# A change to a kernel

A Trainium2 kernel in raw Bass. Each change is traced through the code before it is run; then its result is given, and at the end why.

## The inputs

From the reference program:

~~~python
kernel_name = 'mk_decoder_preln_d4_seqx_r8_2d96be'
~~~

The reference program's inputs, by name, type and shape:

~~~text
x: float32 [4, 256, 256]
ctx_1024: float32 [4, 256, 128]
L0_attn_Wq: float32 [256, 256]
L0_attn_bq: float32 [256]
L0_attn_Wk: float32 [64, 256]
L0_attn_bk: float32 [64]
L0_attn_Wv: float32 [64, 256]
L0_attn_bv: float32 [64]
L0_attn_Wo: float32 [256, 256]
L0_attn_bo: float32 [256]
L0_xattn_in_proj_w: float32 [256, 128]
L0_xattn_conv_w: float32 [256, 1, 4]
L0_xattn_conv_b: float32 [256]
L0_xattn_x_proj_w: float32 [40, 256]
L0_xattn_dt_proj_w: float32 [256, 8]
L0_xattn_dt_proj_b: float32 [256]
L0_xattn_A_log: float32 [256, 16]
L0_xattn_D: float32 [256]
L0_ffn_ln1_w: float32 [256]
L0_ffn_wq: float32 [256, 2048]
L0_ffn_wk: float32 [256, 512]
L0_ffn_wv: float32 [256, 512]
L0_ffn_wo: float32 [2048, 256]
L0_ffn_ln2_w: float32 [256]
L0_ffn_gate_w: float32 [256, 8]
L0_ffn_w1: float32 [8, 256, 1024]
L0_ffn_w2: float32 [8, 1024, 256]
L0_ffn_w3: float32 [8, 256, 1024]
L1_attn_Wq: float32 [256, 256]
L1_attn_bq: float32 [256]
L1_attn_Wk: float32 [256, 256]
L1_attn_bk: float32 [256]
L1_attn_Wv: float32 [256, 256]
L1_attn_bv: float32 [256]
L1_attn_convq_w: float32 [256, 1, 3]
L1_attn_convq_b: float32 [256]
L1_attn_convk_w: float32 [256, 1, 3]
L1_attn_convk_b: float32 [256]
L1_attn_ssm_kernel: float32 [256, 256]
L1_attn_D_skip: float32 [256]
L1_attn_Wo: float32 [256, 256]
L1_attn_bo: float32 [256]
L1_xattn_in_proj_w: float32 [256, 128]
L1_xattn_conv_w: float32 [256, 4]
L1_xattn_conv_b: float32 [256]
L1_xattn_x_proj_w: float32 [40, 256]
L1_xattn_dt_proj_w: float32 [256, 8]
L1_xattn_dt_proj_b: float32 [256]
L1_xattn_A_log: float32 [256, 16]
L1_xattn_D: float32 [256]
L1_ffn_w_gating: float32 [2, 256, 1024]
L1_ffn_w_linear: float32 [1024, 256]
L2_attn_wq: float32 [512, 256]
L2_attn_wk: float32 [128, 256]
L2_attn_wv: float32 [64, 256]
L2_attn_wo: float32 [256, 256]
L2_attn_lambda_q1: float32 [8]
L2_attn_lambda_k1: float32 [8]
L2_attn_lambda_q2: float32 [8]
L2_attn_lambda_k2: float32 [8]
L2_xattn_Wq: float32 [256, 2048]
L2_xattn_Wk: float32 [128, 2048]
L2_xattn_Wv: float32 [128, 2048]
L2_xattn_Wo: float32 [2048, 256]
L2_xattn_gq: float32 [128]
L2_xattn_gk: float32 [128]
L2_ffn_ln1_w: float32 [256]
L2_ffn_ln2_w: float32 [256]
L2_ffn_kv_d_w: float32 [256, 64]
L2_ffn_q_d_w: float32 [256, 64]
L2_ffn_k_u_w: float32 [64, 128]
L2_ffn_v_u_w: float32 [64, 256]
L2_ffn_q_u_w: float32 [64, 128]
L2_ffn_rope_k_w: float32 [256, 128]
L2_ffn_rope_q_w: float32 [64, 128]
L2_ffn_o_w: float32 [256, 256]
L2_ffn_sh_gate: float32 [256, 128]
L2_ffn_sh_up: float32 [256, 128]
L2_ffn_sh_down: float32 [128, 256]
L2_ffn_r_gate: float32 [7, 256, 128]
L2_ffn_r_up: float32 [7, 256, 128]
L2_ffn_r_down: float32 [7, 128, 256]
L2_ffn_router_w: float32 [256, 7]
L2_ffn_router_b: float32 [7]
L3_attn_q_w: float32 [256, 256]
L3_attn_k_w: float32 [16, 256]
L3_attn_v_w: float32 [16, 256]
L3_attn_o_w: float32 [256, 256]
L3_xattn_Wq: float32 [128, 128]
L3_xattn_bq: float32 [128]
L3_xattn_Wk: float32 [128, 128]
L3_xattn_bk: float32 [128]
L3_ffn_gate_w: float32 [256, 768]
L3_ffn_up_w: float32 [256, 768]
L3_ffn_down_w: float32 [768, 256]
L3_ffn_gate_scale: float32 [768]
L3_ffn_up_scale: float32 [768]
L3_ffn_down_scale: float32 [256]
~~~

## The kernel

This version passes the check below. Parts that the changes do not touch are left out, as marked.

~~~python
import math
from contextlib import ExitStack
import numpy as np
import concourse.bass as bass
from concourse import mybir
F32 = mybir.dt.float32
F32R = mybir.dt.float32r
BF16 = mybir.dt.bfloat16
U32 = mybir.dt.uint32
I32 = mybir.dt.int32
ALU = mybir.AluOpType
ACT = mybir.ActivationFunctionType
AX = mybir.AxisListType
P = 128
NB = 4
S = 256
D = 256
# ... lines 18 to 24 left out
def nc_constants():
# ... lines 26 to 32 left out
    half = 1.0 / 10000.0 ** (np.arange(0, 8, 2, dtype=np.float32) / 8)
    ang = (np.arange(S, dtype=np.float32)[:, None] * half[None, :].astype(np.float32)).astype(np.float32)
# ... lines 35 to 46 left out
LAYOUT = {
    "l0a": [("wqkv", P, (2, 384)), ("wo", P, (2, 256)), ("bqkv", 1, (384,)), ("bo", 1, (256,))],
    "ssm": [("inp", P, (256,)), ("cw", P, (2, 4)), ("cb", P, (2,)), ("xw", P, (2, 40)), ("dtw", 8, (256,)), ("dtb", P, (2,)), ("alog", P, (2, 16)), ("dsk", P, (2,))],
# ... lines 50 to 64 left out
def pack_inputs(inp):
# ... lines 66 to 79 left out
    def ssm(p):
        return pk("ssm", dict(inp=g[p + "in_proj_w"].T, cw=kt(g[p + "conv_w"].reshape(256, 4)), cb=col(g[p + "conv_b"]),
                              xw=kt(g[p + "x_proj_w"].T), dtw=g[p + "dt_proj_w"].T,
                              dtb=col(g[p + "dt_proj_b"]), alog=kt(g[p + "A_log"]), dsk=col(g[p + "D"])))
# ... lines 84 to 136 left out
    def tick(self):
        self.sent += self.step
        return self.h, self.step
    def __call__(self, n):
        return self.h, self.base + n * self.step
    def now(self):
        return self.h, self.sent
class Kern:
# ... lines 145 to 155 left out
        self.cos = self.kf[:, 128:144].rearrange("p (q d) -> p q d", q=2)
        self.sin = self.kf[:, 144:160].rearrange("p (q d) -> p q d", q=2)
        self.ones = self.kf[:, 160:288]
        self.rank = self.kf[:, 288:352].rearrange("p (t e) -> p t e", t=NT)
        self.identb = self.kb[:, 0:128]
        self.mask_qk = self.kb[:, 128:256]
        self.mask_kq = self.kb[:, 256:384]
        self.onesb = self.kb[:, 384:512]
        self.ident_swap = self.kb[:, 512:640]
        self.mask_swap = self.kb[:, 640:768]
        self.w = {}
        self.scratch = {n: nc.dram_tensor("scratch_" + n, (NBLK * BLOCK, D), F32, kind="Internal").ap() for n in ("rows", "results")}
        self.bc_rows = nc.dram_tensor("scratch_bc", (32, TOK), F32, kind="Internal").ap()
    def sig(self, name, step=1):
        if name not in self.sigs:
            self.sigs[name] = Sig(self.nc, self.ctx, name, step)
        return self.sigs[name]
    def warm(self, bank, n):
        for _ in range(n):
            self.pe.matmul(bank, self.identb, self.kb[:, 0:512], start=True, stop=True)
    def barrier(self):
        self.nc.all_engine_barrier()
        for s in self.sigs.values():
            s.base = s.sent
    def buffers(self, cx, tag):
        def sb(name, shape, dt=F32):
            return cx.enter_context(self.nc.sbuf_tensor(tag + name, shape, dt))
        return sb
    def load(self, name, dst, src):
        self.sp.dma_start(dst, src).then_inc(*self.sig("ld_" + name, 16).tick())
    def loaded(self, name):
        return self.sigs["ld_" + name].now()
    def weights(self, stage, kind, dst=None, cx=None):
        total = sum(int(np.prod(s)) for _, _, s in LAYOUT[kind])
        t = dst if dst is not None else (cx or self.ctx).enter_context(self.nc.sbuf_tensor("w_" + stage, [P, total], F32))
        self.load(stage, t[:, 0:total], self.dram["w_" + stage])
        at, views = 0, {}
        for name, rows, shape in LAYOUT[kind]:
            n = int(np.prod(shape))
            v = t[0:rows, at:at + n]
            if len(shape) == 2:
                v = v.rearrange("p (a b) -> p a b", a=shape[0])
            views[name] = v
            at += n
        self.w[stage] = views
def start(k, cx):
    k.sel = k.buffers(cx, "")("sel", [P, 16, P], BF16)
    k.load("x", k.x[:, :, :], k.dram["x"])
    k.load("kf", k.kf[:, :], k.dram["k_f32"])
    k.load("ctx", k.ctxT[:, :], k.dram["ctxT"])
    k.weights("l0x", "ssm", cx=cx)
    k.weights("l0a", "l0a", cx=cx)
# ... lines 208 to 214 stand in the diff
    dve.wait_ge(*k.loaded("kf"))
    dve.tensor_copy(k.kb[:, 0:128], k.ident)
    dve.tensor_copy(k.kb[:, 128:384], k.kf[:, 368:624])
    dve.memset(k.kb[:, 384:512], 1.0)
    dve.tensor_copy(k.kb[:, 512:768], k.kf[:, 624:880])
    pool.wait_ge(*k.loaded("kf"))
    pool.tensor_copy(k.sel[:, :, :], k.kf[:, 352:368].unsqueeze(2).to_broadcast([P, 16, P]))
    dve.wait_ge(*k.loaded("x"))
class Norm:
    def __init__(self, k, cx, tag, dst, src):
        sb = k.buffers(cx, tag)
        self.k, self.dst, self.src = k, dst, src
        self.st, self.mv, self.r = sb("st", [P, NT, 6]), sb("mv", [P, NT, 2]), sb("r", [P, NT])
    def dve(self, rms, nth=1, half=False):
        k, dve, v = self.k, self.k.dve, self.k.sig("v")
        st, mv, r, dst, src = self.st, self.mv, self.r, self.dst, self.src
        ms, sq, xn = k.sig("mean_square"), k.sig("root"), k.sig("normed")
        for i in range(NT):
            dve.bn_stats(st[:, i, :], src[:, i, :]).then_inc(*v.tick())
        dve.wait_ge(*v.now())
        for i in range(NT):
            dve.bn_aggr(mv[:, i, :], st[:, i, :]).then_inc(*v.tick())
        dve.wait_ge(*v.now())
        if rms:
            dve.tensor_tensor(r[:, :], mv[:, :, 0], mv[:, :, 0], ALU.mult).then_inc(*v.tick())
            dve.wait_ge(*v.now())
            dve.tensor_tensor(r[:, :], r[:, :], mv[:, :, 1], ALU.add).then_inc(*v.tick())
            dve.wait_ge(*v.now())
            dve.tensor_scalar(r[:, :], r[:, :], EPS, None, ALU.add).then_inc(*ms.tick())
        else:
            dve.tensor_scalar(r[:, :], mv[:, :, 1], EPS, None, ALU.add).then_inc(*ms.tick())
        dve.wait_ge(*sq(nth))
        dve.reciprocal(r[:, :], r[:, :]).then_inc(*v.tick())
        dve.wait_ge(*v.now())
        if half:
            dve.tensor_scalar(r[:, :], r[:, :], 0.5, None, ALU.mult).then_inc(*v.tick())
            dve.wait_ge(*v.now())
        for i in range(NT):
            if rms:
                dve.tensor_scalar(dst[:, i, :], src[:, i, :], r[:, i:i + 1], None, ALU.mult).then_inc(*xn.tick())
            else:
                dve.tensor_scalar(dst[:, i, :], src[:, i, :], mv[:, i, 0:1], r[:, i:i + 1],
                                  ALU.subtract, ALU.mult).then_inc(*xn.tick())
    def act(self, nth=1):
        self.k.act.wait_ge(*self.k.sig("mean_square")(nth))
        self.k.act.activation(self.r[:, :], self.r[:, :], ACT.Sqrt).then_inc(*self.k.sig("root").tick())
QUARTERS = ((0, 0), (0, 4), (1, 0), (1, 4))
class Turned:
    def __init__(self, k, dst, src, scale=None):
        self.k, self.dst, self.src, self.scale = k, dst, src, scale
    def pe(self, ready):
        k, tp = self.k, self.k.sig("turned")
# ... lines 267 to 294 left out
def rope_dve(k, s, o, heads, half, off=0):
    dve, v = k.dve, k.sig("v")
    def tab(t, lo, n):
        return t[:, half, lo:lo + n].unsqueeze(1).to_broadcast([P, heads, n])
# ... lines 299 to 332 left out
class Scan:
    def __init__(self, k, cx, tag, wname):
        sb = k.buffers(cx, tag)
        self.k, self.tag, self.wname = k, tag, wname
        self.dt, self.du, self.y = sb("dt", [P, 2, NB, S]), sb("du", [P, 2, NB, S]), sb("y", [P, 2, NB, S])
        self.An = sb("A", [P, 2, 16])
        self.bs = [sb("bst", [P, NB, S], BF16), sb("cst", [P, NB, S], BF16)]
    def prepare(self):
        k, tag, N, PAD = self.k, self.tag, 16, 3
        pe, act, dve, pool = k.pe, k.act, k.dve, k.pool
        w, dt, du, y, An, bs = k.w[self.wname], self.dt, self.du, self.y, self.An, self.bs
        v, pv = k.sig("v"), k.sig("pool_chain")
        cleared, in_ps, in_sb = k.sig("cleared"), k.sig("inner_ps"), k.sig("inner_sb")
        conv, ex, u_ok = k.sig("conv"), k.sig("conv_act"), k.sig("u_ready")
        low_ps, low_sb, bc_ps, bc_out = k.sig("low_ps"), k.sig("low_sb"), k.sig("bc_ps"), k.sig("bc_out")
        dt_ps, dt_in, dt_ln = k.sig("dt_ps"), k.sig("dt_in"), k.sig("dt_ln")
        with ExitStack() as cx:
            sb = k.buffers(cx, tag)
            u, xp = sb("u", [P, 2, NB, S]), sb("xp", [P, 2, NB, PAD + S])
            t1, t2 = sb("t1", [P, 2, NB, S]), sb("t2", [P, 2, NB, S])
            wr, low = sb("wr", [P, 2, 2, 96]), sb("low", [8, TOK])
            uf = u[:, :, :, :].rearrange("p c b s -> p c (b s)")
            halves = (slice(0, HALF), slice(HALF, TOK))
            BC = [(hf, z) for hf in range(2) for z in range(2)]
            def at_pool():
                pool.wait_ge(*k.loaded(self.wname))
                pool.memset(xp[:, :, :, 0:PAD], 0.0).then_inc(*cleared.tick())
                pool.memset(bs[0][:, :, :], 0.0).then_inc(*cleared.tick())
                pool.memset(bs[1][:, :, :], 0.0).then_inc(*cleared.tick())
                pool.memset(wr[:, :, :, :], 0.0).then_inc(*pv.tick())
                pool.wait_ge(*pv.now())
                for r in range(3):
                    pool.tensor_copy(wr[:, :, 0, 32 * r:32 * r + N], w["xw"][:, :, 8:24]).then_inc(*cleared.tick())
                    pool.tensor_copy(wr[:, :, 1, 32 * r:32 * r + N], w["xw"][:, :, 24:40]).then_inc(*cleared.tick())
            def at_pe():
                pe.wait_ge(*k.loaded(self.wname))
                pe.wait_ge(*k.loaded("ctx"))
                for d in range(2):
                    for hf in range(2):
                        pe.matmul(k.ps[:, 2 * d + hf, :], w["inp"][:, d * P:(d + 1) * P], k.ctxT[:, halves[hf]],
                                  start=True, stop=True).then_inc(*in_ps.tick())
                pe.wait_ge(*u_ok(2))
                pe.wait_ge(*cleared(9))
                for hf in range(2):
                    for c in range(2):
                        last = pe.matmul(k.ps[0:8, 4 + hf, :], w["xw"][:, c, 0:8], uf[:, c, halves[hf]], start=c == 0, stop=c == 1)
                    last.then_inc(*low_ps.tick())
                for i, (hf, z) in enumerate(BC):
                    for c in range(2):
                        last = pe.matmul(k.ps[0:96, (6 + i) % 8, :], wr[:, c, z, :], uf[:, c, halves[hf]], start=c == 0, stop=c == 1)
                    last.then_inc(*bc_ps.tick())
                for d in range(2):
                    for hf in range(2):
                        pe.wait_ge(*low_sb(hf + 1))
                        pe.matmul(k.ps[:, 2 + 2 * d + hf, :], w["dtw"][:, d * P:(d + 1) * P], low[:, halves[hf]],
                                  start=True, stop=True).then_inc(*dt_ps.tick())
            def at_act():
                act.wait_ge(*k.loaded(self.wname))
                act.activation(An[:, :, :], w["alog"], ACT.Exp).then_inc(*k.sig("a_exp").tick())
                for d in range(2):
                    for hf in range(2):
                        act.wait_ge(*in_ps(2 * d + hf + 1))
                        act.copy(xp[:, d, 2 * hf:2 * hf + 2, PAD:PAD + S],
                                 k.ps[:, 2 * d + hf, :].rearrange("p (b s) -> p b s", s=S)).then_inc(*in_sb.tick())
                for d in range(2):
                    act.wait_ge(*conv(d + 1))
                    act.activation(t2[:, d], t1[:, d], ACT.Exp, scale=-1.0).then_inc(*ex.tick())
                for hf in range(2):
                    act.wait_ge(*low_ps(hf + 1))
                    act.copy(low[:, halves[hf]], k.ps[0:8, 4 + hf, :]).then_inc(*low_sb.tick())
                ac = k.sig("a_chain")
                for d in range(2):
                    for hf in range(2):
                        x = dt[:, d].rearrange("p b s -> p (b s)")[:, halves[hf]]
                        tf = xp[:, d].rearrange("p b s -> p (b s)")[:, halves[hf]]
                        act.wait_ge(*dt_in(2 * d + hf + 1))
                        act.activation(x, tf, ACT.Abs).then_inc(*ac.tick())
                        act.wait_ge(*ac.now())
                        act.activation(x, x, ACT.Exp, scale=-1.0).then_inc(*ac.tick())
                        act.wait_ge(*ac.now())
                        act.activation(x, x, ACT.Ln, bias=1.0).then_inc(*dt_ln.tick())
            def at_dve():
                dve.wait_ge(*k.sig("a_exp")(1))
                dve.tensor_scalar(An[:, :, :], An[:, :, :], -1.0, None, ALU.mult).then_inc(*v.tick())
                dve.wait_ge(*cleared(9))
                for d in range(2):
                    dve.wait_ge(*in_sb(2 * d + 2))
                    dve.tensor_scalar(t1[:, d], xp[:, d, :, PAD:PAD + S], w["cw"][:, d, 3:4], w["cb"][:, d:d + 1], ALU.mult, ALU.add).then_inc(*v.tick())
                    for j in range(3):
                        dve.wait_ge(*v.now())
                        dve.scalar_tensor_tensor(t1[:, d], xp[:, d, :, j:j + S], w["cw"][:, d, j:j + 1], t1[:, d],
                                                 ALU.mult, ALU.add).then_inc(*(v if j < 2 else conv).tick())
                for d in range(2):
                    dve.wait_ge(*ex(d + 1))
                    dve.tensor_scalar(t2[:, d], t2[:, d], 1.0, None, ALU.add).then_inc(*v.tick())
                    dve.wait_ge(*v.now())
                    dve.reciprocal(t2[:, d], t2[:, d]).then_inc(*v.tick())
                    dve.wait_ge(*v.now())
                    dve.tensor_tensor(u[:, d], t1[:, d], t2[:, d], ALU.mult).then_inc(*u_ok.tick())
                dve.wait_ge(*u_ok(2))
                for i, (hf, z) in enumerate(BC):
                    ps = k.ps[0:96, (6 + i) % 8, :]
                    hb, mb = t1[0:96, z, 0, :].bitcast(BF16), t1[0:96, z, 1, :].bitcast(BF16)
                    r1 = t2[0:96, z, 0:2, :].rearrange("p a b -> p (a b)")
                    out = bs[z][:, :, :].rearrange("p b s -> p (b s)")[:, halves[hf]]
                    dve.wait_ge(*bc_ps(i + 1))
                    dve.tensor_copy(hb, ps).then_inc(*v.tick())
                    dve.wait_ge(*v.now())
                    dve.tensor_tensor(r1, ps, hb, ALU.subtract).then_inc(*v.tick())
                    dve.tensor_copy(out[0:16], hb[0:16])
                    dve.wait_ge(*v.now())
                    dve.tensor_copy(mb, r1).then_inc(*v.tick())
                    dve.wait_ge(*v.now())
                    dve.tensor_copy(out[32:48], mb[32:48])
                    dve.tensor_tensor(r1, r1, mb, ALU.subtract).then_inc(*v.tick())
                    dve.wait_ge(*v.now())
                    dve.tensor_copy(out[64:80], r1[64:80]).then_inc(*bc_out.tick())
                    dve.wait_ge(*bc_out(i + 1))
                for d in range(2):
                    dve.tensor_scalar(y[:, d], u[:, d], w["dsk"][:, d:d + 1], None, ALU.mult)
                    for hf in range(2):
                        tf = xp[:, d].rearrange("p b s -> p (b s)")[:, halves[hf]]
                        dve.wait_ge(*dt_ps(2 * d + hf + 1))
                        dve.tensor_scalar(tf, k.ps[:, 2 + 2 * d + hf, :], w["dtb"][:, d:d + 1], None, ALU.add).then_inc(*dt_in.tick())
                for d in range(2):
                    for hf in range(2):
                        x = dt[:, d].rearrange("p b s -> p (b s)")[:, halves[hf]]
                        tf = xp[:, d].rearrange("p b s -> p (b s)")[:, halves[hf]]
                        dve.wait_ge(*dt_ln(2 * d + hf + 1))
                        dve.scalar_tensor_tensor(x, tf, 0.0, x, ALU.max, ALU.add).then_inc(*v.tick())
                    dve.wait_ge(*v.now())
                    dve.tensor_tensor(du[:, d], dt[:, d], u[:, d], ALU.mult).then_inc(*v.tick())
            at_pool()
            at_pe()
            at_act()
            at_dve()
            k.barrier()
    def steps(self, cx, banks):
        k, sb = self.k, self.k.buffers(cx, self.tag)
        self.b_bank, self.c_bank, self.one = banks[0], banks[-1], len(banks) == 1
        self.dA, self.dBu, self.h, self.hc = (sb(n, [P, 2, 2, S]) for n in ("dA", "dBu", "h", "hc"))
        self.b_ps, self.c_ps, self.decay = k.sig("scan_b"), k.sig("scan_c"), k.sig("scan_decay")
        self.drive, self.state, self.seen, self.summed = k.sig("scan_drive"), k.sig("scan_state"), k.sig("scan_seen"), k.sig("scan_sum")
        k.dve.memset(self.dA[:, :, :, 0:1], 0.0).then_inc(*k.sig("v").tick())
        k.act.wait_ge(*k.sig("v").now())
    def row(self, t, d):
        return t[:, d].rearrange("p b s -> p (b s)")
    def pe_b(self, i):
        k, n, hf = self.k, i // 2, i % 2
        if i:
            k.pe.wait_ge(*self.drive(2 * i))
            if self.one:
                k.pe.wait_ge(*self.seen(2 * i))
        k.pe.matmul(self.b_bank, self.sel_row(n), self.bs[0][:, 2 * hf:2 * hf + 2, :].rearrange("p b s -> p (b s)"),
                    start=True, stop=True).then_inc(*self.b_ps.tick())
    def pe_c(self, i):
        k, n, hf = self.k, i // 2, i % 2
        if self.one:
            k.pe.wait_ge(*self.drive(2 * i + 2))
        elif i:
            k.pe.wait_ge(*self.seen(2 * i))
# ... lines 494 to 497 left out
    def act(self, i):
        k, n, bb = self.k, i // 2, slice(2 * (i % 2), 2 * (i % 2) + 2)
        for d in range(2):
            if i:
                k.act.wait_ge(*self.state(2 * (i - 1) + d + 1))
            k.act.activation(self.dA[:, d, :, 1:S], self.dt[:, d, bb, 1:S], ACT.Exp, scale=self.An[:, d, n:n + 1]).then_inc(*self.decay.tick())
    def dve_drive(self, i):
        k, bb = self.k, slice(2 * (i % 2), 2 * (i % 2) + 2)
        k.dve.wait_ge(*self.b_ps(i + 1))
        for d in range(2):
            k.dve.tensor_tensor(self.row(self.dBu, d), self.du[:, d, bb].rearrange("p b s -> p (b s)"), self.b_bank, ALU.mult).then_inc(*self.drive.tick())
    def dve_scan(self, i):
        k = self.k
        for d in range(2):
            k.dve.wait_ge(*self.decay(2 * i + d + 1))
            k.dve.wait_ge(*self.drive(2 * i + d + 1))
            k.dve.tensor_tensor_scan(self.row(self.h, d), self.row(self.dA, d), self.row(self.dBu, d), 0.0, ALU.mult, ALU.add).then_inc(*self.state.tick())
    def dve_seen(self, i):
        k = self.k
        k.dve.wait_ge(*self.c_ps(i + 1))
        for d in range(2):
            if i:
                k.dve.wait_ge(*self.summed(2 * (i - 1) + d + 1))
            k.dve.wait_ge(*self.state(2 * i + d + 1))
            k.dve.tensor_tensor(self.row(self.hc, d), self.row(self.h, d), self.c_bank, ALU.mult).then_inc(*self.seen.tick())
    def pool(self, i):
        k, bb = self.k, slice(2 * (i % 2), 2 * (i % 2) + 2)
        for d in range(2):
            yd = self.y[:, d, bb].rearrange("p b s -> p (b s)")
            k.pool.wait_ge(*self.seen(2 * i + d + 1))
            if i > 1:
                k.pool.wait_ge(*self.summed(2 * (i - 2) + d + 1))
            k.pool.tensor_tensor(yd, yd, self.row(self.hc, d), ALU.add).then_inc(*self.summed.tick())
def finish(k, tag, y):
    pe, act, dve, ps = k.pe, k.act, k.dve, k.ps
    halved, tanh, gated, back, v = k.sig("normed"), k.sig("gate"), k.sig("gated"), k.sig("scan_back"), k.sig("v")
    with ExitStack() as cx:
        sb = k.buffers(cx, tag)
        z, g = sb("z", [P, NT, D]), sb("g", [P, NT, D])
        norm = Norm(k, cx, tag, z, k.x)
        def at_act():
            norm.act()
            for b in range(NB):
                act.wait_ge(*halved(2 * b + 2))
                act.activation(g[:, 2 * b:2 * b + 2, :], z[:, 2 * b:2 * b + 2, :], ACT.Tanh).then_inc(*tanh.tick())
        def at_dve():
            norm.dve(False, half=True)
            for b in range(NB):
                gb, zb = g[:, 2 * b:2 * b + 2, :], z[:, 2 * b:2 * b + 2, :]
                dve.wait_ge(*tanh(b + 1))
                dve.scalar_tensor_tensor(gb, gb, 1.0, zb, ALU.add, ALU.mult).then_inc(*v.tick())
            dve.wait_ge(*v.now())
            for b in range(NB):
                dve.tensor_tensor(y[:, :, b, :], y[:, :, b, :], g[:, 2 * b:2 * b + 2, :], ALU.mult).then_inc(*gated.tick())
            for b in range(NB):
                xv = k.x[:, 2 * b:2 * b + 2, :].rearrange("p a b -> p (a b)")
                dve.wait_ge(*back(b + 1))
                dve.tensor_tensor(xv, xv, ps[:, b, :], ALU.add)
        def at_pe():
            for b in range(NB):
                pe.wait_ge(*gated(b + 1))
                for lt in range(2):
                    for d in range(2):
                        last = pe.transpose(ps[:, b, (lt * 2 + d) * P:(lt * 2 + d + 1) * P], y[:, d, b, lt * P:(lt + 1) * P], k.ident)
                last.then_inc(*back.tick())
        at_act()
        at_dve()
        at_pe()
        k.barrier()
class Ssm:
    STEPS, RING = 32, 3
    def __init__(self, k, cx, tag, wname):
        sb = k.buffers(cx, tag)
        self.k, self.tag, self.wname, self.w = k, tag, wname, k.w[wname]
        self.dt, self.du, self.y = sb("dt", [P, 2, NB, S]), sb("du", [P, 2, NB, S]), sb("y", [P, 2, NB, S])
        self.An, self.low = sb("A", [P, 2, 16]), sb("low", [40, TOK])
        self.cleared, self.in_ps, self.in_sb = k.sig("cleared"), k.sig("inner_ps"), k.sig("inner_sb")
        self.conv, self.tanh, self.u_ok = k.sig("conv"), k.sig("conv_act"), k.sig("u_ready")
        self.low_ps, self.low_sb, self.bc_out = k.sig("low_ps"), k.sig("low_sb"), k.sig("blk0", 16)
        self.dt_ps, self.dt_in, self.dt_ln = k.sig("dt_ps"), k.sig("dt_in"), k.sig("dt_ln")
        self.a_exp = k.sig("a_exp")
    def buffers(self, cx):
        sb = self.k.buffers(cx, self.tag)
        self.xp, self.u, self.th = sb("xp", [P, 2, NB, 3 + S]), sb("u", [P, 2, NB, S]), sb("th", [P, 2, NB, S])
        self.cwh, self.cbh = sb("cwh", [P, 2, 4]), sb("cbh", [P, 2])
    def pool_pads(self):
        self.k.pool.memset(self.xp[:, :, :, 0:3], 0.0).then_inc(*self.cleared.tick())
    def pe_inner(self, banks):
        k, w = self.k, self.w
        k.pe.wait_ge(*k.loaded(self.wname))
        k.pe.wait_ge(*k.loaded("ctx"))
        for d in range(2):
            for hf in range(2):
                k.pe.matmul(banks[2 * d + hf], w["inp"][:, d * P:(d + 1) * P], k.ctxT[:, hf * HALF:(hf + 1) * HALF],
                            start=True, stop=True).then_inc(*self.in_ps.tick())
    def act_inner(self, banks):
        k = self.k
        for d in range(2):
            for hf in range(2):
                k.act.wait_ge(*self.in_ps(2 * d + hf + 1))
                k.act.copy(self.xp[:, d, 2 * hf:2 * hf + 2, 3:3 + S], banks[2 * d + hf].rearrange("p (b s) -> p b s", s=S)).then_inc(*self.in_sb.tick())
    def dve_conv(self):
        k, w, v, dve = self.k, self.w, self.k.sig("v"), self.k.dve
        dve.wait_ge(*k.loaded(self.wname))
        dve.tensor_scalar(self.cwh[:, :, :], w["cw"], 0.5, None, ALU.mult).then_inc(*v.tick())
        dve.tensor_scalar(self.cbh[:, :], w["cb"], 0.5, None, ALU.mult).then_inc(*v.tick())
        dve.wait_ge(*v.now())
        dve.wait_ge(*self.cleared(1))
        for d in range(2):
            dve.wait_ge(*self.in_sb(2 * d + 2))
            dve.tensor_scalar(self.u[:, d], self.xp[:, d, :, 3:3 + S], self.cwh[:, d, 3:4], self.cbh[:, d:d + 1], ALU.mult, ALU.add).then_inc(*v.tick())
        for j in range(3):
            at = v.sent
            for d in range(2):
                dve.wait_ge(v.h, at - 1 + d)
                dve.scalar_tensor_tensor(self.u[:, d], self.xp[:, d, :, j:j + S], self.cwh[:, d, j:j + 1], self.u[:, d],
                                         ALU.mult, ALU.add).then_inc(*(v if j < 2 else self.conv).tick())
    def act_tanh(self):
        for d in range(2):
            self.k.act.wait_ge(*self.conv(d + 1))
            self.k.act.activation(self.th[:, d], self.u[:, d], ACT.Tanh).then_inc(*self.tanh.tick())
    def dve_u(self):
        for d in range(2):
            self.k.dve.wait_ge(*self.tanh(d + 1))
            self.k.dve.scalar_tensor_tensor(self.u[:, d], self.th[:, d], 1.0, self.u[:, d], ALU.add, ALU.mult).then_inc(*self.u_ok.tick())
    def pe_low(self, banks):
        k, uf = self.k, self.u[:, :, :, :].rearrange("p c b s -> p c (b s)")
        k.pe.wait_ge(*self.u_ok(2))
        for hf in range(2):
            for c in range(2):
                last = k.pe.matmul(banks[hf][0:40, :], self.w["xw"][:, c, :], uf[:, c, hf * HALF:(hf + 1) * HALF], start=c == 0, stop=c == 1)
            last.then_inc(*self.low_ps.tick())
    def act_low(self, banks):
        for hf in range(2):
            self.k.act.wait_ge(*self.low_ps(hf + 1))
            self.k.act.copy(self.low[:, hf * HALF:(hf + 1) * HALF], banks[hf][0:40, :]).then_inc(*self.low_sb.tick())
    def sp_rows(self):
        self.k.sp.wait_ge(*self.low_sb(2))
        self.k.sp.dma_start(self.k.bc_rows, self.low[8:40, :]).then_inc(*self.bc_out.tick())
    def pe_dt(self, banks):
        for d in range(2):
            for hf in range(2):
                self.k.pe.wait_ge(*self.low_sb(hf + 1))
                last = self.k.pe.matmul(banks[d][:, hf, :], self.w["dtw"][:, d * P:(d + 1) * P], self.low[0:8, hf * HALF:(hf + 1) * HALF],
                                        start=True, stop=True)
            last.then_inc(*self.dt_ps.tick())
    def dve_dt(self, banks):
        for d in range(2):
            t = self.th[:, d].rearrange("p (h b) s -> p h (b s)", h=2)
            self.k.dve.wait_ge(*self.dt_ps(d + 1))
            self.k.dve.tensor_scalar(t, banks[d], self.w["dtb"][:, d:d + 1], None, ALU.add).then_inc(*self.dt_in.tick())
    def act_dt(self):
        act, ac = self.k.act, self.k.sig("a_chain")
        at = ac.sent
        for d in range(2):
            act.wait_ge(*self.dt_in(d + 1))
            act.activation(self.dt[:, d], self.th[:, d], ACT.Abs).then_inc(*ac.tick())
        for d in range(2):
            act.wait_ge(ac.h, at + d + 1)
            act.activation(self.dt[:, d], self.dt[:, d], ACT.Exp, scale=-1.0).then_inc(*ac.tick())
        for d in range(2):
            act.wait_ge(ac.h, at + d + 3)
            act.activation(self.dt[:, d], self.dt[:, d], ACT.Ln, bias=1.0).then_inc(*self.dt_ln.tick())
    def dve_du(self):
        dve, v = self.k.dve, self.k.sig("v")
        at = v.sent
        for d in range(2):
            dve.wait_ge(*self.dt_ln(d + 1))
            dve.scalar_tensor_tensor(self.dt[:, d], self.th[:, d], 0.0, self.dt[:, d], ALU.max, ALU.add).then_inc(*v.tick())
        for d in range(2):
            dve.wait_ge(v.h, at + d + 1)
            dve.tensor_tensor(self.du[:, d], self.dt[:, d], self.u[:, d], ALU.mult).then_inc(*v.tick())
    def dve_y(self):
        for d in range(2):
            self.k.dve.wait_ge(*self.u_ok(d + 1))
            self.k.dve.tensor_scalar(self.y[:, d], self.u[:, d], self.w["dsk"][:, d:d + 1], None, ALU.mult)
    def act_a(self):
        self.k.act.wait_ge(*self.k.loaded(self.wname))
        self.k.act.activation(self.An[:, :, :], self.w["alog"], ACT.Exp).then_inc(*self.a_exp.tick())
    def dve_a(self):
        self.k.dve.wait_ge(*self.a_exp(1))
        self.k.dve.tensor_scalar(self.An[:, :, :], self.An[:, :, :], -1.0, None, ALU.mult)
    def steps(self, cx):
        k, sb = self.k, self.k.buffers(cx, self.tag)
        self.bc = sb("bc", [P, self.RING, 2, HALF])
# ... lines 683 to 689 stand in the diff
        return t.rearrange("p b s -> p (b s)")
    def half(self, i):
        return slice(2 * (i % 2), 2 * (i % 2) + 2)
    def sp(self, g):
        k, (i, r) = self.k, (g // 3 + 2, g % 3)
        for i in ([0, 1] if g == 0 else [i] if r == 2 and i < self.STEPS else []):
            n, hf = i // 2, i % 2
            if i == 0:
                k.sp.wait_ge(*self.bc_out.now())
            if i >= self.RING:
                k.sp.wait_ge(*self.drive(2 * (i - self.RING) + 2))
                k.sp.wait_ge(*self.seen(2 * (i - self.RING) + 2))
            src = k.bc_rows.rearrange("(z n) t -> n z t", z=2)[n:n + 1, :, hf * HALF:(hf + 1) * HALF]
            k.sp.dma_start(self.bc[:, i % self.RING, :, :], src.to_broadcast([P, 2, HALF])).then_inc(*self.fetched[i % self.RING].tick())
    def act(self, g):
        k, (i, r) = self.k, divmod(g, 3)
        if r == 0 and i < self.STEPS:
            for d in range(2):
                if i >= 2:
                    k.act.wait_ge(*self.state(2 * (i - 2) + d + 1))
                k.act.activation(self.dA[:, i % 2, d, :, 1:S], self.dt[:, d, self.half(i), 1:S], ACT.Exp,
                                 scale=self.An[:, d, i // 2:i // 2 + 1]).then_inc(*self.decay.tick())
    def dve(self, g):
        k, (i, r) = self.k, (g // 3 - 1, g % 3)
        if r == 0 and 0 <= i < self.STEPS:
            for d in range(2):
                k.dve.wait_ge(*self.decay(2 * i + d + 1))
                k.dve.wait_ge(*self.drive(2 * i + d + 1))
                if i:
                    k.dve.wait_ge(*self.seen(2 * (i - 1) + d + 1))
                k.dve.tensor_tensor_scan(self.row(self.h[:, d]), self.row(self.dA[:, i % 2, d]), self.row(self.dBu[:, i % 2, d]), 0.0,
                                         ALU.mult, ALU.add).then_inc(*self.state.tick())
        if r == 1 and 0 <= i < self.STEPS:
# ... lines 723 to 729 stand in the diff
        if r == 0 and i < self.STEPS:
            k.pool.wait_ge(*self.fetched[i % self.RING](i // self.RING + 1))
            for d in range(2):
                if i >= 2:
                    k.pool.wait_ge(*self.state(2 * (i - 2) + d + 1))
                k.pool.tensor_tensor(self.row(self.dBu[:, i % 2, d]), self.row(self.du[:, d, self.half(i)]), self.bc[:, i % self.RING, 0, :],
# ... lines 736 to 747 stand in the diff
        self.R = 32 if 3 * hd + 2 <= 32 else 64
        self.PAR = P // self.R
        self.NJ = H // self.PAR
        self.KS = max(KV, self.PAR)
        self.KJ = self.KS // self.PAR
        self.shared = self.KJ < self.NJ
        self.octets = [(m, half) for m in range(self.NJ // 4) for half in range(self.PAR // 2)]
        self.parts = [(0, 0), (0, 1), (1, None)] if causal else [(0, 0), (0, 1), (1, 0), (1, 1)]
        self.units = [(j, half) for j in range(self.NJ) for half in range(self.PAR // 2)]
    def rows(self, par, n):
        return slice(self.R * par, self.R * par + n)
    def kj(self, j):
        return j * self.KJ // self.NJ
    def value(self, j, par):
        return self.kj(j) * self.PAR + par if self.KV >= self.PAR else 0
def small_attention(k, tag, hs, q, kk, vv, o, scan=None):
    pe, act, dve, pool, sp, ps = k.pe, k.act, k.dve, k.pool, k.sp, k.ps
    hd, R, PAR, NJ, KJ, KS, NB2, causal = hs.hd, hs.R, hs.PAR, hs.NJ, hs.KJ, hs.KS, hs.NB2, hs.causal
    H, K, NO, SPO, NU, NB_ = hs.H, 3 * hs.hd, len(hs.octets), len(hs.parts), len(hs.units), 3 if hs.causal else 2
    NC, LEAD = NO * SPO, 3 if PAR == 4 else 2
    scale = 1.0 / math.sqrt(hd)
    turns = [("k", x, min(4, KJ - x)) for x in range(0, KJ, 4)] + [("q", x, 4) for x in range(0, NJ, 4)]
    NT_ = len(turns)
    cleared, hi_ok, lo_ok, dup_ok = k.sig("cleared"), k.sig("head_hi"), k.sig("head_lo"), k.sig("spread")
    turned, t_sb = k.sig("stack_turned"), k.sig("stack_act")
    unit_ps, unit_max, joined, max_turned, max_taken = k.sig("unit_ps"), k.sig("unit_max"), k.sig("max_joined"), k.sig("max_turned"), k.sig("max_taken")
    rows = k.sig("max_rows", 16)
    scored, weighed, product, copied, backed, normed = k.sig("scored"), k.sig("weighed"), k.sig("product"), k.sig("out_copied"), k.sig("out_back"), k.sig("out_normed")
    vc = k.sig("v")
    def turns_at(s):
        return [i for i in range(NT_) if min(LEAD + i * max(1, (NC - 1 - LEAD) // NT_), NC - 1) == s]
    def units_at(s):
        return [u for u in range(NU) if u * (NC - 2) // NU == s]
    def octet_at(n, lag):
        O, r = divmod(n - lag - SPO, SPO)
        return [O] if r == 0 and 0 <= O < NB2 * NO else []
    STEPS = [divmod(i, NC) for i in range((NB2 + 2) * NC + LEAD)]
    TAIL = range(NB2 * NC, NB2 * NC + 4)
    uses, place = [], {}
    for it, s in [divmod(i, NC) for i in range((NB2 + 2) * NC + LEAD + 4)]:
        n = (it - 2) * NC + s - LEAD
        if it < NB2:
            uses += [("turn", it, i) for i in turns_at(s)]
        if 0 <= it - 1 < NB2:
            uses += [("unit", it - 1, u) for u in units_at(s)] + ([("rows", it - 1, 0)] if s == NC - 2 else [])
        uses += [("weigh", O, 0) for O in octet_at(n, 1)] + [("back", O, 0) for O in octet_at(n, 2)]
    for i, u in enumerate(uses):
        place[u] = i
    def ring(*u):
        return ps[:, 2 * (place[u] % 2):2 * (place[u] % 2) + 2, :]
    def ring_free(*u):
        if place[u] < 2:
# ... lines 800 to 808 left out
    with ExitStack() as cx:
# ... lines 810 to 820 left out
        def at_pe():
# ... lines 822 to 833 left out
            def unit(b, u):
                z, (j, half) = b % 3, hs.units[u]
# ... lines 836 to 839 left out
                for qt in range(2):
                    w = P if causal and qt == 0 else S
                    at = qt * (P if causal else S)
                    for a in range(2):
                        r = hs.rows(2 * half + a, K)
# ... lines 845 to 861 left out
            def score(n):
                b, x = n // NC, n % NC
                z, (m, half), (kt, p) = b % 3, hs.octets[x // SPO], hs.parts[x % SPO]
# ... lines 865 to 871 left out
                for i in range(0, len(js), step):
                    for a in range(2):
                        r, bank = hs.rows(2 * half + a, K + 2), ps[:, 4 + 2 * (n % 2) + a, :]
# ... lines 875 to 881 left out
            def weigh(O):
                b, (m, half) = O // NO, hs.octets[O % NO]
# ... lines 884 to 886 left out
                for a in range(2):
                    for kt in range(2):
                        q0 = P if causal and kt else 0
                        for g in range(4):
                            last = pe.matmul(banks[32 * g:32 * g + 32, a, q0:S], vv[:, hs.values(b, kt), hs.value(4 * m + g, 2 * half + a), :],
# ... lines 892 to 901 left out
            for it, s in STEPS:
# ... lines 903 to 924 left out
        def at_act():
# ... lines 926 to 941 left out
            def exponent(n):
# ... lines 943 to 947 left out
                if p is None:
                    act.activation(PT[:, O % 2, :, 1, :, P:S], banks.rearrange("p a (j s) -> p a j s", s=P), ACT.Exp, scale=scale).then_inc(*weighed.tick())
                else:
                    act.activation(PT[:, O % 2, :, kt, 2 * p:2 * p + 2, :].rearrange("p a j s -> p a (j s)"), banks, ACT.Exp, scale=scale).then_inc(*weighed.tick())
# ... lines 952 to 957 left out
            for it, s in STEPS:
# ... lines 959 to 973 left out
        def at_dve():
# ... lines 975 to 978 left out
            def largest(b, u):
                j, half = hs.units[u]
# ... lines 981 to 984 left out
                dve.tensor_reduce(M[:, 2 * half:2 * half + 2, j, :], src.rearrange("p a (c n) -> p a c n", c=NB_), AX.X, ALU.max).then_inc(*unit_max.tick())
# ... lines 986 to 996 left out
            def normalise(O):
                b, (m, half) = O // NO, hs.octets[O % NO]
# ... lines 999 to 1004 left out
                for qt in range(2):
                    out = o[:, 2 * b + qt, :].rearrange("p (j a d) -> p a j d", a=PAR, d=hd)[:, 2 * half:2 * half + 2, 4 * m:4 * m + 4, :]
# ... lines 1007 to 1010 left out
            for it, s in STEPS:
# ... lines 1012 to 1028 left out
        def at_pool():
            for it, s in STEPS:
# ... lines 1031 to 1036 left out
        def at_sp():
            for it, s in STEPS:
# ... lines 1039 to 1194 left out
def l0f_attention(k, h, xT):
# ... lines 1196 to 1212 left out
    STEPS = range(-8, N + 11)
    uses, place = [], {}
    for n in STEPS:
# ... lines 1216 to 1231 left out
    with ExitStack() as cx:
# ... lines 1233 to 1239 left out
        def at_pe():
# ... lines 1241 to 1312 left out
            for n in STEPS:
# ... lines 1314 to 1323 left out
        def at_act():
            def exponent(u):
# ... lines 1326 to 1328 left out
                for a in range(2):
                    for qt in range(2):
                        r = slice(0, P) if qt == 0 else slice(P, 384)
                        last = act.activation(pr[:, u % 3, a, r], ps[:, 2 * (u % 2) + a, r], ACT.Exp, scale=scale,
# ... lines 1333 to 1364 left out
            for n in STEPS:
# ... lines 1366 to 1376 left out
        def at_dve():
# ... lines 1378 to 1409 left out
            for n in STEPS:
# ... lines 1411 to 1458 left out
class Slots:
# ... lines 1460 to 1464 left out
        self.before, self.again, self.limit, self.block = sb("before", [P, P]), sb("again", [P, 8, NT]), sb("limit", [P, 4]), sb("block", [P, NBLK])
# ... lines 1466 to 1468 left out
    def pool_constants(self):
        pool, made = self.k.pool, self.k.sig("tables")
# ... lines 1471 to 1486 left out
    def dve(self, pr):
# ... lines 1488 to 1508 left out
        dve.wait_ge(*k.sig("tables")(3))
# ... lines 1510 to 1533 left out
def l0f_router(k, h, xT, xn, slots):
# ... lines 1535 to 1537 left out
    with ExitStack() as cx:
# ... lines 1539 to 1549 left out
        def at_act():
# ... lines 1551 to 1553 left out
            act.activation(pr[:, :, :], pr[:, :, :], ACT.Exp).then_inc(*ex.tick())
# ... lines 1555 to 1923 left out
        self.k, self.M, self.I = k, M, I
# ... lines 1925 to 1937 left out
        k, M, I, v = self.k, self.M[:, slot, :], self.I[:, slot, :], self.k.sig("v")
# ... lines 1939 to 1947 left out
        k, M, I = self.k, self.M[:, slot, :], self.I[:, slot, :]
# ... lines 1949 to 1952 left out
        k, M, I = self.k, self.M[:, slot, :], self.I[:, slot, :]
# ... lines 1954 to 1957 left out
        k, M, I = self.k, self.M[:, slot, :], self.I[:, slot, :]
        k.pool.wait_ge(*k.sig("quant_round")(n + 1))
        k.pool.tensor_tensor(dst, I, M, ALU.subtract).then_inc(*k.sig("quant_done").tick())
def quantise_weights(k, quant, w8, raw, n):
# ... lines 1962 to 1969 left out
    def at_dve():
        for i in range(C + 1):
# ... lines 1972 to 1974 left out
            if i:
                quant.dve_round(col(raw, i - 1), (i - 1) % 3, i - 1, mine(i - 1), sum(not mine(x) for x in range(i)))
# ... lines 1977 to 1985 left out
def l1_ffn(k):
# ... lines 1987 to 1991 left out
    with ExitStack() as cx:
# ... lines 1993 to 1996 left out
        M, I, act8 = sb("M", [P, 3, HALF]), sb("I", [P, 3, HALF]), sb("act8", [P, 2, 8, HALF], BF16)
# ... lines 1998 to 2018 left out
        N = 16
# ... lines 2020 to 2071 left out
        def at_dve():
# ... lines 2073 to 2087 left out
            for n in range(N + 1):
# ... lines 2089 to 2091 left out
                if n:
                    quant.dve_over(af[:, (n - 1) % 3, :], (n - 1) % 3, n - 1, mine(n - 1))
                    quant.dve_round(af[:, (n - 1) % 3, :], (n - 1) % 3, n - 1, mine(n - 1), sum(not mine(x) for x in range(n)))
# ... lines 2095 to 2113 left out
def l2_attention(k):
# ... lines 2115 to 2119 left out
    with ExitStack() as cx:
# ... lines 2121 to 2123 left out
        with ExitStack() as c2:
# ... lines 2125 to 2141 left out
            def at_act():
# ... lines 2143 to 2153 left out
                act.activation(l2[:, :], l2[:, :], ACT.Exp).then_inc(*lam_ex.tick())
# ... lines 2155 to 2189 left out
def l2_cross(k):
# ... lines 2191 to 2206 left out
    STEPS = [(b, s) for b in range(NB + 1) for s in range(H)]
    uses = [u for b, s in STEPS if b < NB for u in pieces(b, s)]
# ... lines 2209 to 2222 left out
    with ExitStack() as cx:
# ... lines 2224 to 2244 left out
        def at_pe():
# ... lines 2246 to 2319 left out
            for it, s in STEPS + [(NB + 1, s) for s in range(4)]:
# ... lines 2321 to 2332 left out
        def at_act():
            def exponent(n):
# ... lines 2335 to 2338 left out
                for qt in range(2):
                    act.activation(pr[:, n % 3, qt, :], ps[:, n % 2, qt * S:(qt + 1) * S], ACT.Exp, scale=rs[:, b % 2, 1, qt, h:h + 1],
# ... lines 2341 to 2362 left out
            for it, s in STEPS + [(NB + 1, s) for s in range(4)]:
# ... lines 2364 to 2376 left out
        def at_dve():
# ... lines 2378 to 2429 left out
            for it, s in STEPS + [(NB + 1, s) for s in range(4)]:
# ... lines 2431 to 2456 left out
        def at_pool():
# ... lines 2458 to 2466 left out
            for it, s in STEPS:
# ... lines 2468 to 2565 left out
def l2f_router(k, h, xT, pr, cw):
# ... lines 2567 to 2569 left out
    with ExitStack() as cx:
# ... lines 2571 to 2578 left out
        def at_act():
# ... lines 2580 to 2582 left out
            act.activation(p7, ps[:, 4, 0:64].rearrange("p (t e) -> p t e", e=8)[:, :, 0:7], ACT.Exp, scale=-1.0).then_inc(*ex.tick())
# ... lines 2584 to 2598 left out
def l2f_experts(k, h, xT, cw):
# ... lines 2600 to 2603 left out
    with ExitStack() as cx:
# ... lines 2605 to 2635 left out
        def at_act():
            for n in range(2 * NE):
# ... lines 2638 to 2640 left out
                act.activation(sg[:, n % 2, :], ps[:, (2 * n) % 6, :], ACT.Exp, scale=-1.0).then_inc(*ex.tick())
# ... lines 2642 to 2717 left out
def l3_cross(k):
# ... lines 2719 to 2722 left out
    with ExitStack() as cx:
# ... lines 2724 to 2751 left out
        def at_act():
# ... lines 2753 to 2757 left out
            for t in range(NT):
                act.wait_ge(*neg(t + 1))
                act.activation(at[:, t, :], ps[:, (4 + t) % 8, 0:S], ACT.Exp, bias=mx[:, t:t + 1], accum_out=sm[:, t:t + 1]).then_inc(*ex.tick())
# ... lines 2761 to 2789 left out
def l3_ffn(k):
# ... lines 2791 to 2794 left out
    with ExitStack() as cx:
# ... lines 2796 to 2800 left out
        M, I, sdb = sb("M", [P, 3, HALF]), sb("I", [P, 3, HALF]), sb("sdb", [P, D])
# ... lines 2802 to 2819 left out
        N = 2 * F
# ... lines 2821 to 2843 left out
        def at_act():
            for n in range(N):
# ... lines 2846 to 2851 left out
                act.activation(s, g, ACT.Exp, scale=-1.0).then_inc(*ex.tick())
# ... lines 2853 to 2923 left out
~~~

## The check

Each version is built for the chip and then run in the instruction-level simulator with its race detector on. The run must end, and the outputs must be finite and agree with the reference within bounds. A version can fail by a data race, a semaphore race, a deadlock, NaN or inf, wrong values, a read of memory that it has not written, or a refusal by the build. The simulator fills memory that was never written with NaN and refuses most reads of bytes that still belong to an earlier tile.

## Change 1, to the kernel above

~~~diff
--- before.py
+++ after.py
@@ -208,7 +208,7 @@
     k.weights("l1x", "ssm", cx=cx)
     k.weights("l0f", "l0f", cx=cx)
     dve, pool = k.dve, k.pool
-    zero, zeroed = k.buffers(cx, "")("zero", [P, D]), k.sig("zeroed")
+    zero, zeroed = k.buffers(cx, "")("zero", [P, D]), k.sig("tables")
     pool.memset(zero[:, :], 0.0).then_inc(*zeroed.tick())
     k.sp.wait_ge(*zeroed.now())
     k.load("clear", k.scratch["rows"].rearrange("(q p) d -> p q d", p=P), zero[:, :].unsqueeze(1).to_broadcast([P, NBLK * BLOCK // P, D]))
@@ -683,7 +683,8 @@
         self.dA, self.dBu, self.hc = (sb(n, [P, 2, 2, 2, S]) for n in ("dA", "dBu", "hc"))
         self.h = sb("h", [P, 2, 2, S])
         self.fetched = [k.sig(f"scan_rows{i}", 16) for i in range(self.RING)]
-        self.decay, self.drive, self.state, self.seen, self.summed = (k.sig("scan_" + n) for n in ("decay", "drive", "state", "seen", "sum"))
+        self.decay, self.drive, self.state, self.seen = (k.sig("scan_" + n) for n in ("decay", "drive", "state", "seen"))
+        self.summed = k.sig("scan_added", 16)
         k.dve.memset(self.dA[:, :, :, :, 0:1], 0.0).then_inc(*k.sig("v").tick())
         k.act.wait_ge(*k.sig("v").now())
     def row(self, t):
@@ -723,7 +724,7 @@
             for d in range(2):
                 k.dve.wait_ge(*self.state(2 * i + d + 1))
                 if i >= 2:
-                    k.dve.wait_ge(*self.summed(2 * (i - 2) + d + 1))
+                    k.dve.wait_ge(*self.summed(i - 1))
                 k.dve.tensor_tensor(self.row(self.hc[:, i % 2, d]), self.row(self.h[:, d]), self.bc[:, i % self.RING, 1, :], ALU.mult).then_inc(*self.seen.tick())
     def pool(self, g):
         k, (i, r) = self.k, divmod(g, 3)
@@ -736,12 +737,11 @@
                                      ALU.mult).then_inc(*self.drive.tick())
         i -= 1
         if r == 2 and 0 <= i < self.STEPS:
-            for d in range(2):
-                yd = self.row(self.y[:, d, self.half(i)])
-                k.pool.wait_ge(*self.seen(2 * i + d + 1))
-                if i >= 2:
-                    k.pool.wait_ge(*self.summed(2 * (i - 2) + d + 1))
-                k.pool.tensor_tensor(yd, yd, self.row(self.hc[:, i % 2, d]), ALU.add).then_inc(*self.summed.tick())
+            k.pool.wait_ge(*self.seen(2 * i + 2))
+            if i >= 2:
+                k.pool.wait_ge(*self.summed(i - 1))
+            k.pool.dma_start(self.y[:, :, self.half(i)].rearrange("p d b s -> p d (b s)"), self.hc[:, i % 2].rearrange("p d b s -> p d (b s)"),
+                             accum_op=ALU.add).then_inc(*self.summed.tick())
 class Heads:
     def __init__(self, H, KV, hd, causal, batches, values):
         self.H, self.KV, self.hd, self.causal, self.NB2, self.values = H, KV, hd, causal, batches, values
~~~

### Trace

1. The hunks, in order.
 - `start`: `zeroed` becomes `k.sig("tables")`. Touches the Pool memset of `zero` and the SP wait before the load named "clear".
 - `Ssm.steps`: `summed` leaves the "scan_" family and becomes `k.sig("scan_added", 16)`.
 - `Ssm.dve`: for i >= 2 the wait before writing `hc[:, i % 2, d]` becomes `summed(i - 1)`.
 - `Ssm.pool`: two `tensor_tensor` adds per step become one `pool.dma_start` from `hc[:, i % 2]` into `y[:, :, half(i)]` with `accum_op=ALU.add`. The waits are `seen(2 * i + 2)` and, for i >= 2, `summed(i - 1)`.

2. Hunk 1, the shared name. `Sig` counts `sent`; `__call__(n)` gives base + n*step, and `barrier` sets base to sent. `start` ticks "tables" once, so sent is 1 and SP waits for 1. That is the memset's increment, the first on the name. Could this extra tick satisfy `dve.wait_ge(*k.sig("tables")(3))` in `Slots.dve` early? If a `k.barrier()` lies between `start` and `pool_constants`, base is 1, the three table ticks bring 2, 3, 4, and the wait is for 4. Without one the wait is for 3, met after only two of the three tables. The call sites are left out. `finish` ends in a barrier and serves the first layer's SSM, while `Slots` serves the router `l0f_router`, but where `pool_constants` is issued is not printed. No finding rests on this hunk.

3. Hunk 2, the step size. Every `Ssm` use of `summed` is in printed lines. `tick` gives 16 and `summed(n)` gives base + 16n. `Scan.steps` still uses "scan_sum" with step 1 under a different name, so the two step sizes do not mix. 32 DMAs add 512. Consistent.

4. Operands of the DMA. `y` is [P, 2, NB, S]; `y[:, :, 0:2]` merges b and s into [128, 2, 512] with a step of 1024 floats over d. `hc[:, i % 2]` is [128, 2, 2, 256], merged to [128, 2, 512]. Shapes agree, dim 0 is the partition, and the last run is 2048 contiguous bytes. Both sides are fp32 SBUF. The Trainium skill's page "DMA: Bandwidth & Descriptors" ties accumulate to GpSimd's queue, which is the issuer here. The destination names each element once. Legal as printed.

5. First writers. `dve_y` writes `y` on DVE without an increment. Is it complete before DMA 0 adds? DMA 0 waits `seen(2)`, the increment of a later DVE instruction on a strict FIFO engine, and the old Pool add rested on the same completion. For `hc`, `seen(2)` is the d = 1 product of step 0, later on the same queue than d = 0, so one wait covers both. i = 0 waits 2, i = 1 waits 4, i = 31 waits 64. The source is covered.

6. Cycle check. DVE at step i needs DMAs 0..i-2 by count. Pool issues DMA i-2 in its trip g = 3(i-1)+2, behind `seen(2(i-2)+2)`, which DVE gives before step i. `dBu` in Pool's trip waits on `state` and `fetched`, neither depending on the new sum in a ring. No deadlock appears.

7. What does the count `summed(i - 1)` prove? Take base 0.
 - i = 0: Pool issues DMA 0 (hc slot 0, y half 0), no sum wait.
 - i = 1: Pool waits `seen(4)` only and issues DMA 1 (hc slot 1, y half 1). Nothing has waited for DMA 0, so both may be in flight.
 - i = 2: DVE waits `summed(1)` = 16 before overwriting hc slot 0, which DMA 0 reads. Pool later waits 16 before issuing DMA 2, which reads and writes y half 0, the bytes of DMA 0.
 The intended giver of 16 is DMA 0. Both DMAs increment this one semaphore.

8. Can DMA 1 fill that count? The same skill page says a DMA's 16 is collected from engines finishing independently, and that when two DMAs in flight share a semaphore, a wait for an earlier one's total can pass on the later one's increments before the earlier has landed. It also says one issuing queue does not order completion. So eight increments of DMA 0 and eight of DMA 1 meet the 16. No other printed wait separates them: `seen` and `state` are DVE increments, and `drive` is Pool's.

9. Does the hazard close later? Middle trip i = 17: before DMA 16 is issued Pool has waited `summed(15)` = 240, nominally DMAs 0..14, so DMA 15 may be in flight when DMA 16 goes out. The wait at i = 17 is `summed(16)` = 256, meant for DMA 15, while DMA 16 also adds. Last trip i = 31: the wait is 480, meant for DMA 29, with DMA 30 outstanding. Each wait from i = 2 on has the same fault. The fetches in the same class avoid it: `self.fetched[i % self.RING]` gives each ring slot its own semaphore. The old Pool adds incremented in the order of one FIFO engine, so their count was exact; that property went with them.

10. Consequence for data. A wait of 16 passed early lets DVE write hc slot 0 while DMA 0 reads it, and lets DMA 2 accumulate on y half 0 beside DMA 0. The skill page warns that an accumulate beside another write of the same bytes loses one. These accesses depend on the ambiguous wait.

11. The tail. DMAs 30 and 31 get no later wait in the printed `Ssm` lines: the largest is `summed(30)` = 480 of 512. `finish` reads `y[:, :, b, :]` on DVE. `barrier` calls `all_engine_barrier()` and resets bases; whether it holds for an outstanding DMA is not stated, and the caller between loop and `finish` is left out. A further possible data race on `y`, but later than step 2.

12. Weighing. Shapes, queue, cycle and first writers hold. The "tables" rename depends on unseen barriers. The fault met first is the wait for 16 at i = 2, which increments of DMA 0 and DMA 1 can jointly meet; nothing orders DMA 1's increments with it. Behind it stand the data races on `hc` and `y`, and the unawaited last two DMAs. The forecast is a semaphore race on "scan_added", with a data race as the next likeliest report.

Verdict before the run: it fails with a semaphore race (chance of passing: 10 in 100).

### Result

The version failed with a semaphore race.

~~~text
SemaphoreRace: DVE (I-1871) waits for semaphore $141 s_scan_added >= 16, which can be met by Pool (I-2550) (incremented it to 16) and also by Pool (I-2557) (incremented it to 32): on hardware the wait may pass after either.
~~~

## Trying a fix

Steps 7 and 8 found this fault: DVE I-1871 is the wait for 16 at i = 2, Pool I-2550 is DMA 0 and I-2557 DMA 1. Each `hc` slot needs its own count. Step 11's unawaited DMAs 30 and 31 get a closing Pool wait too.

~~~diff
--- before.py
+++ after.py
@@ -685,5 +685,5 @@
         self.fetched = [k.sig(f"scan_rows{i}", 16) for i in range(self.RING)]
         self.decay, self.drive, self.state, self.seen = (k.sig("scan_" + n) for n in ("decay", "drive", "state", "seen"))
-        self.summed = k.sig("scan_added", 16)
+        self.summed = [k.sig(f"scan_added{i}", 16) for i in range(2)]
         k.dve.memset(self.dA[:, :, :, :, 0:1], 0.0).then_inc(*k.sig("v").tick())
         k.act.wait_ge(*k.sig("v").now())
@@ -725,5 +725,5 @@
                 k.dve.wait_ge(*self.state(2 * i + d + 1))
                 if i >= 2:
-                    k.dve.wait_ge(*self.summed(i - 1))
+                    k.dve.wait_ge(*self.summed[i % 2](i // 2))
                 k.dve.tensor_tensor(self.row(self.hc[:, i % 2, d]), self.row(self.h[:, d]), self.bc[:, i % self.RING, 1, :], ALU.mult).then_inc(*self.seen.tick())
     def pool(self, g):
@@ -740,7 +740,10 @@
             k.pool.wait_ge(*self.seen(2 * i + 2))
             if i >= 2:
-                k.pool.wait_ge(*self.summed(i - 1))
+                k.pool.wait_ge(*self.summed[i % 2](i // 2))
             k.pool.dma_start(self.y[:, :, self.half(i)].rearrange("p d b s -> p d (b s)"), self.hc[:, i % 2].rearrange("p d b s -> p d (b s)"),
-                             accum_op=ALU.add).then_inc(*self.summed.tick())
+                             accum_op=ALU.add).then_inc(*self.summed[i % 2].tick())
+            if i == self.STEPS - 1:
+                for s in self.summed:
+                    k.pool.wait_ge(*s.now())
 class Heads:
     def __init__(self, H, KV, hd, causal, batches, values):
~~~

DMA i goes out only after Pool has waited for DMA i-2 on the same slot's semaphore, so each count has one possible giver. The wait for i // 2 completions covers exactly the slot's earlier DMAs. Pool ends with 256 on both slots, before a barrier that likely precedes `finish`. Remaining risks are one more semaphore, a left-out caller, and the shared name "tables", whose count rests on a likely barrier. Chance of passing: 82 in 100.

The patched version passed the check.

The pass confirms that one semaphore per `hc` slot cures the fault; each has at most one DMA in flight, and the DMAs of steps i - 1 and i may still overlap. The patched version was not run on a chip. The closing Pool waits give up nothing in the loop, but no run tested them alone. That a barrier precedes `finish` is a guess at left-out lines. Making Pool wait for each DMA before issuing the next would also do, at the cost of that overlap.

## Why change 1 failed

The rule is in the message and in the Trainium skill's "DMA: Bandwidth & Descriptors": the 16 is gathered from engines that finish independently, so two DMAs in flight on one semaphore can meet a wait jointly. Before the change, Pool's adds incremented in order. By that page a chip could be harmed too: `hc` overwritten while read, or an addition to `y` lost (not run).

The trace in hindsight. The forecast before the run was right. Step 7 found the missing wait between the first two DMAs, and step 8 decided it with the jointly filled 16. The counts 240, 256, 480 and 512 recompute. Step 2 rested on left-out call sites; the patched version keeps `k.sig("tables")` in `start` and passed, so the shared name did no harm in that run. Step 11's second doubt, the last two DMAs unawaited in the printed lines, was reported by no run. The patched version waits `s.now()` on both semaphores after step 31, 16 DMAs or 256 above base each, so whether the wait was needed stays untested.

To carry over. When compute instructions that increment in order are replaced by DMAs, check for each wait whether a DMA that it does not count can be in flight on the same semaphore beside one that it counts; if so, partial increments of the two can meet the count. An uncounted DMA ordered after the wait, or after the increments that the wait counts, does no harm.
